# A change to a kernel

A Trainium2 kernel in Tile for eight cores. Each change is traced through the code before it is run; then its result is given, and at the end why.

## The inputs

From the reference program:

~~~python
kernel_name = 'mk_sandwich_d1_jaxref_r4_c7c149'
~~~

The reference program's inputs, by name, type and shape, before any split over the cores:

~~~text
L0_attn_x: bfloat16 [2, 4096, 256]
L0_attn_rms_w: bfloat16 [256]
L0_attn_W_in: bfloat16 [256, 1024]
L0_attn_conv_w: bfloat16 [512, 1, 4]
L0_attn_conv_b: bfloat16 [512]
L0_attn_W_x: bfloat16 [512, 544]
L0_attn_W_dt: bfloat16 [512, 512]
L0_attn_A_log: bfloat16 [512, 16]
L0_attn_W_out: bfloat16 [512, 256]
L0_ffn_router_w1: bfloat16 [256, 128]
L0_ffn_router_w2: bfloat16 [128, 16]
L0_ffn_w1: bfloat16 [16, 256, 512]
L0_ffn_w2: bfloat16 [16, 256, 512]
L0_ffn_w3: bfloat16 [16, 512, 256]
~~~

## The kernel

This version passes the check below. Parts that the changes do not touch are left out, as marked.

~~~python
import numpy as np
import concourse.bass as bass
from concourse import mybir
from concourse.kernels.custom_comms.mesh import tile_mesh_allgather_device, tile_mesh_alltoall_device
BF = mybir.dt.bfloat16
F = mybir.dt.float32
U32 = mybir.dt.uint32
AL = mybir.AluOpType
ACT = mybir.ActivationFunctionType
AX = mybir.AxisListType
ET = mybir.EngineType
G8 = [list(range(8))]
NS = [128, 256, 256, 256, 128]
OF = [0, 128, 384, 640, 896]
NP = len(NS)
EPS = 1e-5
HC_POOL = (2, 5)
def input_shard_spec():
    ax = ("core_a", "core_b", "hbm")
    return {"L0_ffn_w1": (ax, None, None), "L0_ffn_w2": (ax, None, None), "L0_ffn_w3": (ax, None, None)}
def _tables():
    p = np.arange(128)
    e, R, s = p // 64, (p // 8) % 8, p % 8
    b = R // 4
    L = p // 32
    same = (L[:, None] == L[None, :])
# ... lines 27 to 30 left out
    of, n = np.array(OF)[k], np.array(NS)[k]
# ... lines 32 to 45 left out
    for c in range(8):
        for R_ in range(8):
            for e_ in range(2):
                for mine in range(2):
                    pc[c, 8 + (R_ * 2 + e_) * 2 + mine] = (R_, e_) < (c, mine)
    return cst, mats, pc, tail
def kernel(tc, ins, outs):
    nc = tc.nc
    V, S, P, T = nc.vector, nc.scalar, nc.gpsimd, nc.tensor
    I = {k.replace("L0_attn_", "").replace("L0_ffn_", ""): v for k, v in ins.items()}
# ... lines 56 to 66 left out
    with tc.sbuf_pool(name="c", bufs=1) as C, tc.tile_pool(name="ps", bufs=1, space=bass.MemoryType.PSUM) as PS, \
         tc.tile_pool(name="dr", bufs=1, space=bass.MemoryType.DRAM) as D, \
         tc.sbuf_pool(name="sm", bufs=1) as SM:
        wpool = tc.sbuf_pool(name="w", bufs=1)
        W = wpool.__enter__()
        def mm(name="mm"):
            return PS.tile([128, 512], F, name=name, tag="mm", bufs=2)
        def mb(name="mb"):
            return PS.tile([128, 512], F, name=name, tag="mb", bufs=1)
        order = tc.manual_schedule(engines={ET.Pool, ET.SP, ET.DVE})
        order.__enter__()
        xa = C.tile([128, 8, 256], BF, name="xa")
        xh = C.tile([12, 2, 256], BF, name="xh")
        nc.sync.dma_start(xa[:, 0], xf[bass.ds(base1, 128), :])
        nc.sync.dma_start(xh[0:3, 0], xf[bass.ds(hoff, 3), :])
        mats = C.tile([128, 4, 128], F, name="mats")
        S.dma_start(mats[:], mats_d[:, :].rearrange("p (a m) -> p a m", a=4))
        ident, same, tri, spread = (mats[:, i, :] for i in range(4))
        wxf = W.tile([128, 4, 512], BF, name="wxf", tag="u", bufs=3)
        S.dma_start(wxf[:], I["W_x"][:, 0:512].rearrange("(j p) m -> p j m", p=128))
        win = C.tile([128, 2, 1024], BF, name="win")
        S.dma_start(win[:], I["W_in"][:, :].rearrange("(k p) m -> p k m", p=128))
        wdt = W.tile([128, 4, 512], BF, name="wdt", tag="u", bufs=3)
        S.dma_start(wdt[:], I["W_dt"][:, :].rearrange("(j p) m -> p j m", p=128))
        wbc = C.tile([128, 4, 32], BF, name="wbc")
        cw = C.tile([128, 4, 4], BF, name="cw")
        rmsw = C.tile([128, 2], BF, name="rmsw")
        nc.sync.dma_start(rmsw[:], I["rms_w"][:].rearrange("(k p) -> p k", p=128))
        pc = C.tile([128, 40], F, name="pc")
# ... lines 96 to 98 left out
        def piece_base(k):
            return (base1 if NS[k] == 128 else base2) + 4 * OF[k]
        def load_x(k):
            o, n = OF[k] // 128, NS[k]
            nc.sync.dma_start(xa[:, o:o + n // 128], xf[bass.ds(piece_base(k), n), :].rearrange("(h p) d -> p h d", p=128))
        cb = C.tile([128, 4], BF, name="cb")
        nc.sync.dma_start(cb[:], I["conv_b"][:].rearrange("(j p) -> p j", p=128))
        load_x(1)
        for k in range(1, NP):
            nc.sync.dma_start(xh[3 * k - 3:3 * k, 1], xf[bass.ds(piece_base(k) - 3, 3), :])
        nc.sync.dma_start(wbc[:], I["W_x"][:, 512:544].rearrange("(j p) m -> p j m", p=128))
        ala = C.tile([64, 16], BF, name="ala")
        for j in range(4):
            o = nc.sync.snap(pid * 16 + j * 128)
            nc.sync.dma_start(ala[16 * j:16 * j + 16, :], I["A_log"][:, :][bass.ds(o, 16), :])
        for k in range(2, NP):
            load_x(k)
        wout = C.tile([128, 4, 256], BF, name="wout")
        rw1 = C.tile([128, 2, 128], BF, name="rw1")
        rw2 = C.tile([128, 16], BF, name="rw2")
        cst = C.tile([128, 8], F, name="cst")
        tl = C.tile([128, 52], F, name="tl")
        rw1f = C.tile([128, 2, 128], F, name="rw1f")
        rw2f = C.tile([128, 16], F, name="rw2f")
        wpr = C.tile([128, 2, 4, 512], F, name="wpr")
        winf = C.tile([128, 2, 512], F, name="winf")
        cwb = W.tile([128, 512, 4], BF, name="cwb", tag="hc", bufs=3)
        S.dma_start(cwb[:], I["conv_w"][:, :, :].rearrange("c o k -> (o c k)").unsqueeze(0).to_broadcast([128, 2048]).rearrange("p (c k) -> p c k", k=4))
        def mkwpr():
            for kt in range(2):
                for t in range(4):
                    (V if t % 2 else P).tensor_tensor(wpr[:, kt, t, :], win[:, kt, 0:512], cwb[:, :, t], AL.mult)
                V.tensor_copy(winf[:, kt, :], win[:, kt, 512:1024])
        def late_loads():
            nc.sync.dma_start(wout[:], I["W_out"][:, :].rearrange("(j p) m -> p j m", p=128))
            nc.sync.dma_start(rw1[:], I["router_w1"][:, :].rearrange("(k p) m -> p k m", p=128))
            nc.sync.dma_start(rw2[:], I["router_w2"][:, :])
            nc.sync.dma_start(cst[:], cst_d[:, :])
            nc.sync.dma_start(tl[:], tail_d[:, :])
            P.tensor_copy(rw1f[:], rw1[:])
            P.tensor_copy(rw2f[:], rw2[:])
        negh = C.tile([128, 16], F, name="negh")
        V.memset(negh[:], -0.5)
        mv = C.tile([128, 10, 2], F, name="mv")
        V.memset(mv[:], 1.0)
        rr = C.tile([128, 10], F, name="rr")
        ss = C.tile([128, 10], F, name="ss")
        nm = C.tile([128, 10], F, name="nm")
        sel = C.tile([128, 2, 8, 128], BF, name="sel")
        sel1 = C.tile([64, 8, 8], F, name="sel1")
        nA = C.tile([128, 8], F, name="nA")
        ysel = C.tile([128, 8, 2, 128], BF, name="ysel")
        nmask = C.tile([128, 16], F, name="nmask")
        V.memset(sel[:], 0.0)
        V.memset(ysel[:], 0.0)
        P.memset(sel1[:], 1.0)
        P.affine_select(sel1[:], sel1[:], pattern=[[-8, 8], [-1, 8]], compare_op=AL.is_equal, fill=0.0, base=0, channel_multiplier=1)
        P.memset(nmask[:], 1.0)
        P.affine_select(nmask[:], nmask[:], pattern=[[-8, 16]], compare_op=AL.is_ge, fill=0.0, base=0, channel_multiplier=1)
        P.affine_select(nmask[:], nmask[:], pattern=[[8, 16]], compare_op=AL.is_ge, fill=0.0, base=7, channel_multiplier=-1)
        V.tensor_copy(sel[0:64, 0].rearrange("c j (n d) -> c j n d", d=8), sel1[:].unsqueeze(2).to_broadcast([64, 8, 16, 8]))
        identb = C.tile([128, 128], BF, name="identb")
        V.tensor_copy(identb[:], ident)
        V.tensor_copy(sel[64:128, 1], sel[0:64, 0])
        def bn(dst, src, n):
            st = SM.tile([128, 6], F, name="st", tag="st", bufs=6)
            V.bn_stats(st[:n], src)
            V.bn_aggr(dst, st[:n])
        def col(i):
            return i + 1 if i else 0
        va = SM.tile([128, 10], F, name="va")
        def scales(c0, n):
            v_, m_ = va[:, c0:c0 + n], mv[:, c0:c0 + n, 1]
            r_, s_ = rr[:, c0:c0 + n], ss[:, c0:c0 + n]
            V.tensor_scalar(v_, m_, EPS, None, AL.add)
            P.tensor_tensor(r_, v_, negh[:, 0:n], AL.pow)
            yield
            V.tensor_tensor(v_, r_, r_, AL.mult)
            V.tensor_tensor(v_, v_, m_, AL.mult)
            V.tensor_scalar(v_, v_, EPS, None, AL.add)
            P.tensor_tensor(v_, v_, negh[:, 0:n], AL.pow)
            yield
            V.tensor_tensor(s_, v_, r_, AL.mult)
            V.scalar_tensor_tensor(nm[:, c0:c0 + n], mv[:, c0:c0 + n, 0], -1.0, s_, AL.mult, AL.mult)
        cwf = C.tile([128, 4, 4], F, name="cwf")
        rmsf = C.tile([128, 2], F, name="rmsf")
        rmsm = C.tile([128, 2], F, name="rmsm")
        cbf = C.tile([128, 4], F, name="cbf")
        diag = C.tile([128, 4, 4, 128], BF, name="diag")
        def mkdiag(j):
            for t in range(4):
                V.tensor_scalar(diag[:, j, t, :], identb[:], cwf[:, j, t:t + 1], None, AL.mult)
        wxt = W.tile([128, 4, 512], BF, name="wxt", tag="u", bufs=3)
        for kt in range(4):
            pt = PS.tile([128, 512], BF, name="ptx", tag="dp", bufs=3)
            for j in range(4):
                T.transpose(pt[:, j * 128:j * 128 + 128], wxf[:, j, kt * 128:kt * 128 + 128], identb[:])
            S.copy(wxt[:, kt, :], pt[:])
        wc = C.tile([128, 4, 512], BF, name="wc")
        def mkwc(j):
            pt = PS.tile([128, 512], F, name="pwc", tag="dp", bufs=3)
            for kt in range(4):
                T.matmul(pt[:], wxt[:, kt, j * 128:j * 128 + 128], wdt[:, kt, :], start=(kt == 0), stop=(kt == 3))
            S.copy(wc[:, j, :], pt[:])
        bn(mv[:, 0, :], xa[:, 0, :], 128)
        bn(mv[0:3, 1, :], xh[0:3, 0], 3)
        g = scales(0, 2)
        next(g)
        V.tensor_copy(rmsf[:], rmsw[:])
        V.tensor_scalar(rmsm[:], rmsf[:], pc[:, 0:1], None, AL.mult)
        next(g)
        V.tensor_copy(cwf[:], cw[:])
        mkdiag(0)
        for _ in g:
            pass
        hal = C.tile([128, 2, 15], F, name="hal")
        def halo(w):
            n, p0 = (3, 0) if w == 0 else (12, 3)
            c = 1 if w == 0 else 9
            xnh = C.tile([12, 256], F, name=f"xnh{w}")
            V.tensor_scalar(xnh[:n], xh[0:n, w], mv[0:n, c, 0:1], ss[0:n, c:c + 1], AL.subtract, AL.mult)
            yield
            ph = mb("ph")
            for kt in range(2):
                T.transpose(ph[:, kt * 12:kt * 12 + n], xnh[:n, kt * 128:kt * 128 + 128], ident[0:n, 0:n])
            yield
            rm = rmsm if w == 0 else rmsf
            for kt in range(2):
                V.tensor_scalar(hal[:, kt, p0:p0 + n], ph[:, kt * 12:kt * 12 + n], rm[:, kt:kt + 1], None, AL.mult)
            yield
        def late_consts():
            pa = PS.tile([128, 8, 16], F, name="pa", tag="mb", bufs=1)
            for j in range(8):
                T.matmul(pa[:, j, :], sel[0:64, 0, j, :], ala[:], start=True, stop=True)
            am = C.tile([128, 8, 16], F, name="am")
            V.tensor_tensor(am[:], pa[:], nmask[:].unsqueeze(1).to_broadcast([128, 8, 16]), AL.mult)
            V.tensor_reduce(nA[:], am[:], AX.X, AL.add)
            pt = PS.tile([128, 8, 64], BF, name="pt", tag="mb", bufs=1)
            for j in range(8):
                T.transpose(pt[:, j, :], sel[0:64, 0, j, :], identb[0:64, 0:64])
            V.tensor_copy(ysel[:, :, 0, 0:64], pt[:])
            V.tensor_copy(ysel[:, :, 1, 64:128], pt[:])
        hlast = C.tile([128, 8, 2], BF, name="hlast")
        lg = C.tile([16, 1024], F, name="lg")
        xalld = D.tile([8192, 256], BF, name="xalld")
        outf = out[:, :, :].rearrange("b t d -> (b t) d")
        st_ = {}
        def front(k):
            n, i0 = NS[k], OF[k] // 128
            nt = n // 128
            first = k == 0
            xn = W.tile([128, nt, 256], F, name="xn", tag="xn", bufs=2)
            for h in range(nt):
                c = col(i0 + h)
                if first:
                    V.tensor_scalar(xn[:, h, :], xa[:, i0 + h, :], mv[:, c, 0:1], ss[:, c:c + 1], AL.subtract, AL.mult)
                else:
                    S.activation(xn[:, h, :], xa[:, i0 + h, :], ACT.Identity, bias=nm[:, c:c + 1], scale=ss[:, c:c + 1])
            yield
            xnT = mm("xnT")[:, 0:2 * n].rearrange("p (k t) -> p k t", k=2)
# ... lines 259 to 262 left out
            xs = W.tile([128, 4, n], F, name="xs", tag="xs", bufs=1)
            xsh = W.tile([128, 4, n], BF, name="xsh", tag="xsh", bufs=1)
            xsl = W.tile([128, 4, n], BF, name="xsl", tag="xsl", bufs=1)
            sres = W.tile([128, 4, n], F, name="sres", tag="sres", bufs=3)
            st_["sres", k] = sres
            both = W.tile([128, 2, 4, n], BF, name="both", tag="both", bufs=2)
            if not first:
                for _ in front2(k, n, xnT, xs, xsh, xsl, sres, both):
                    yield
                return
            xhi = W.tile([128, 2, n + 4], BF, name="xhi", tag="xhi", bufs=2)
            xlo = W.tile([128, 2, n + 4], BF, name="xlo", tag="xlo", bufs=2)
# ... lines 275 to 282 left out
            ph_ = W.tile([128, 4, n + 4], BF, name="xph", tag="x2", bufs=2)
            pl_ = W.tile([128, 4, n + 4], BF, name="xpl", tag="x2", bufs=2)
            def w_in(dst, j, lo, hi):
                m = 0
                for xx in (xhi, xlo):
                    for kt in range(2):
                        T.matmul(dst, win[:, kt, j * 128:j * 128 + 128], xx[:, kt, lo:hi], start=(m == 0), stop=(m == 3))
                        m += 1
            def pre(j):
                pm = mm("pm")
                w_in(pm[:, 0:n + 3], j, 0, n + 3)
                return pm
            def hi_(j, pm):
                S.copy(ph_[:, j, 0:n + 3], pm[:, 0:n + 3])
            def lo_(j, pm):
                V.tensor_tensor(pl_[:, j, 0:n + 3], pm[:, 0:n + 3], ph_[:, j, 0:n + 3], AL.subtract)
            def conv(jj):
                pm = mm("cv")
                for j2 in range(2):
                    j = jj * 2 + j2
                    m = 0
                    for xx in (ph_, pl_):
                        for t in range(4):
                            T.matmul(pm[:, j2 * n:j2 * n + n], diag[:, j, t, :], xx[:, j, t:t + n], start=(m == 0), stop=(m == 7))
                            m += 1
                return pm
            def silu(jj, pm):
                for j2 in range(2):
                    j = jj * 2 + j2
                    S.activation(xs[:, j, :], pm[:, j2 * n:j2 * n + n], ACT.Silu, bias=cbf[:, j:j + 1])
            def split(jj):
                j = slice(2 * jj, 2 * jj + 2)
                (V if first else P).tensor_tensor(xsl[:, j, :], xs[:, j, :], xsh[:, j, :], AL.subtract)
            def xshc(jj):
                j = slice(2 * jj, 2 * jj + 2)
                (V.tensor_copy if first else S.copy)(xsh[:, j, :], xs[:, j, :])
            def res(jj):
                pm = mm("rs")
                for j2 in range(2):
                    w_in(pm[:, j2 * n:j2 * n + n], 4 + jj * 2 + j2, 3, n + 3)
                return pm
            def res_act(jj, pm):
                S.activation(sres[:, jj * 2:jj * 2 + 2, :], pm[:, 0:2 * n].rearrange("p (a t) -> p a t", a=2), ACT.Silu)
            def dtm(jj):
                pm = mm("dt")
                for j2 in range(2):
                    j = jj * 2 + j2
                    m = 0
                    for xx in (xsh, xsl):
                        for kt in range(4):
                            T.matmul(pm[:, j2 * n:j2 * n + n], wc[:, kt, j * 128:j * 128 + 128], xx[:, kt, :], start=(m == 0), stop=(m == 7))
                            m += 1
                return pm
            def dta(jj, pm):
                S.activation(both[:, 0, jj * 2:jj * 2 + 2, :], pm[:, 0:2 * n].rearrange("p (a t) -> p a t", a=2), ACT.Softplus)
            def dtx(jj):
                V.tensor_tensor(both[:, 1, jj * 2:jj * 2 + 2, :], both[:, 0, jj * 2:jj * 2 + 2, :], xsh[:, jj * 2:jj * 2 + 2, :], AL.mult)
# ... lines 340 to 362 left out
            c1 = conv(1)
            r0 = None if first else res(0)
            yield
            silu(1, c1)
            if not first:
                res_act(0, r0)
                r1 = res(1)
            yield
            xshc(1)
            if not first:
                res_act(1, r1)
            yield
# ... lines 375 to 384 left out
            bc = W.tile([32, n], BF, name="bc", tag="bc", bufs=2)
# ... lines 386 to 389 left out
            bcd = D.tile([32, 8, n], BF, name=f"bcd{k}")
# ... lines 391 to 396 left out
            bd = D.tile([2, 64, 8, n], BF, name=f"bd{k}")
            tile_mesh_alltoall_device(tc, bd[:], both[:], "R (S a) q j t -> S q (j a) R t", replica_groups=G8, stream="a")
            st_[k] = (bd, bcd)
            yield
            if first:
# ... lines 402 to 406 left out
        def front2(k, n, xnT, xs, xsh, xsl, sres, both):
            xc = W.tile([128, 2, n + 4], F, name="xc", tag="xc", bufs=2)
            for kt in range(2):
                S.activation(xc[:, kt, 3:n + 3], xnT[:, kt, :], ACT.Copy, scale=rmsf[:, kt:kt + 1])
            V.tensor_copy(xc[:, :, 0:3], hal[:, :, 3 * k:3 * k + 3])
            yield
            cv = []
            for jj in range(2):
                pm = mm("cv")
                cv.append(pm)
                for j2 in range(2):
                    j = jj * 2 + j2
                    for th in range(2):
                        for t in (2 * th, 2 * th + 1):
                            for kt in range(2):
                                T.matmul(pm[:, j2 * n:j2 * n + n], wpr[:, kt, t, j * 128:j * 128 + 128], xc[:, kt, t:t + n],
                                         start=(t == 0 and kt == 0), stop=(t == 3 and kt == 1))
                        if n == 256 or th:
                            yield
            for j in range(4):
                S.activation(xs[:, j, :], cv[j // 2][:, (j % 2) * n:(j % 2) * n + n], ACT.Silu, bias=cbf[:, j:j + 1])
            yield
            for jj in range(2):
                S.copy(xsh[:, 2 * jj:2 * jj + 2, :], xs[:, 2 * jj:2 * jj + 2, :])
            yield
            yield
            for jj in range(2):
                j = slice(2 * jj, 2 * jj + 2)
                P.tensor_tensor(xsl[:, j, :], xs[:, j, :], xsh[:, j, :], AL.subtract)
            yield
            pb = mm("bcp")
            m = 0
            for xx in (xsh, xsl):
                for kt in range(4):
                    T.matmul(pb[0:32, 0:n], wbc[:, kt, :], xx[:, kt, :], start=(m == 0), stop=(m == 7))
                    m += 1
            def dtm(jj, pm, j2):
                j = jj * 2 + j2
                m = 0
                for xx in (xsh, xsl):
                    for kt in range(4):
                        T.matmul(pm[:, j2 * n:j2 * n + n], wc[:, kt, j * 128:j * 128 + 128], xx[:, kt, :], start=(m == 0), stop=(m == 7))
                        m += 1
            d = [mm("dt")]
            dtm(0, d[0], 0)
            dtm(0, d[0], 1)
            yield
            bc = W.tile([32, n], BF, name="bc", tag="bc", bufs=2)
            S.copy(bc[:], pb[0:32, 0:n])
            d.append(mm("dt"))
            dtm(1, d[1], 0)
            dtm(1, d[1], 1)
            yield
            bcd = D.tile([32, 8, n], BF, name=f"bcd{k}")
            tile_mesh_allgather_device(tc, bcd[:], bc[:], "R n t -> S n R t", replica_groups=G8, stream="a")
            for jj in range(2):
                S.activation(both[:, 0, jj * 2:jj * 2 + 2, :], d[jj][:, 0:2 * n].rearrange("p (a t) -> p a t", a=2), ACT.Softplus)
            yield
            for jj in range(2):
                V.tensor_tensor(both[:, 1, jj * 2:jj * 2 + 2, :], both[:, 0, jj * 2:jj * 2 + 2, :], xsh[:, jj * 2:jj * 2 + 2, :], AL.mult)
            yield
            bd = D.tile([2, 64, 8, n], BF, name=f"bd{k}")
            tile_mesh_alltoall_device(tc, bd[:], both[:], "R (S a) q j t -> S q (j a) R t", replica_groups=G8, stream="a")
            st_[k] = (bd, bcd)
            yield
            rs_ = []
            for jj in range(2):
                pm = mm("rs")
                rs_.append(pm)
                for j2 in range(2):
                    j = jj * 2 + j2
                    for kt in range(2):
                        T.matmul(pm[:, j2 * n:j2 * n + n], winf[:, kt, j * 128:j * 128 + 128], xc[:, kt, 3:n + 3], start=(kt == 0), stop=(kt == 1))
                yield
            for jj in range(2):
                S.activation(sres[:, jj * 2:jj * 2 + 2, :], rs_[jj][:, 0:2 * n].rearrange("p (a t) -> p a t", a=2), ACT.Silu)
            yield
        SL = [(k, j) for k in range(NP) for j in range(8)]
        dxs, us, aa, hhs, hcs, kk = {}, {}, {}, {}, {}, {}
        def loads(k):
            n = NS[k]
            bd, bcd = st_[k]
            bb = W.tile([128, 8 * n], BF, name="bb", tag="bb", bufs=2)
            cc = W.tile([128, 8 * n], BF, name="cc", tag="cc", bufs=2)
            dts = W.tile([128, 4 * n], BF, name="dts", tag="dts", bufs=2)
            for b in range(2):
                nc.sync.dma_start(dts[64 * b:64 * b + 64, :], bd[0, :, 4 * b:4 * b + 4].rearrange("c r t -> c (r t)"))
            nc.sync.dma_start(bb[:], bcd[0:16].rearrange("n r t -> n (r t)").unsqueeze(1).to_broadcast([16, 8, 8 * n]))
            kk[k] = (bb, cc, dts)
        def load_cc(k):
            n = NS[k]
            nc.sync.dma_start(kk[k][1][:], st_[k][1][16:32].rearrange("n r t -> n (r t)").unsqueeze(1).to_broadcast([16, 8, 8 * n]))
        def load_dx(s):
            k, j = s
            n = NS[k]
            if j == 0:
                loads(k)
            dx = W.tile([128, 8 * n], BF, name="dx", tag="dx", bufs=3)
            nc.sync.dma_start(dx[:], st_[k][0][1, 8 * j:8 * j + 8].rearrange("d r t -> d (r t)").unsqueeze(0).to_broadcast([16, 8, 8 * n]))
            dxs[s] = dx
            if j == 0:
                load_cc(k)
        def mul_u(s):
            k, j = s
            n = NS[k]
            u = W.tile([128, 8 * n], BF, name="u", tag="u", bufs=3)
            (V if s == (0, 0) else P).tensor_tensor(u[:], dxs[s][:], kk[k][0][:], AL.mult)
            us[s] = u
        def decay(s, b):
            k, j = s
            L = 4 * NS[k]
            a = W.tile([128, L], F, name="a", tag="a", bufs=4)
            for q in range(L // 512):
                dp = PS.tile([128, 512], F, name="dp", tag="dp", bufs=3)
                T.matmul(dp[:], sel[:, b, j, :], kk[k][2][:, q * 512:q * 512 + 512], start=True, stop=True)
                S.activation(a[:, q * 512:q * 512 + 512], dp[:], ACT.Exp, scale=nA[:, j:j + 1])
            aa[s, b] = a
        def scan(s, b):
            k, j = s
            L = 4 * NS[k]
            if b == 0:
                hhs[s] = W.tile([128, 2 * L], BF, name="hh", tag="hh", bufs=3)
            V.tensor_tensor_scan(hhs[s][:, b * L:b * L + L], aa[s, b][:], us[s][:, b * L:b * L + L],
                                 0.0 if k == 0 else hlast[:, j, b:b + 1], AL.mult, AL.add)
        def keep(s):
            k, j = s
            if k < NP - 1:
                V.tensor_copy(hlast[:, j, :], hhs[s][:].rearrange("p (b t) -> p b t", b=2)[:, :, 4 * NS[k] - 1])
        def mul_c(s):
            k, j = s
            hcs[s] = W.tile([128, 8 * NS[k]], BF, name="hc", tag="hc", bufs=3)
            (P if j in HC_POOL else V).tensor_tensor(hcs[s][:], hhs[s][:], kk[k][1][:], AL.mult)
        def outp(s):
            k, j = s
            L = 4 * NS[k]
            if j == 0:
                st_["yp", k] = [PS.tile([128, 512], F, name=f"yp{b}", tag=f"yp{b}", bufs=1) for b in range(2)]
            yp = st_["yp", k]
            nq = L // 512
            for b in range(2):
                for q in range(nq):
                    T.matmul(yp[b][:], ysel[:, j, q, :], hcs[s][:, b * L + q * 512:b * L + q * 512 + 512],
                             start=(j == 0 and q == 0), stop=(j == 7 and q == nq - 1))
        def ycopy(k):
            n = NS[k]
            y64 = W.tile([64, 8, n], F, name="y64", tag="y64", bufs=1)
            w = 512 // n
            for b in range(2):
                for q in range(4 * n // 512):
                    r = 4 * b + w * q
                    S.copy(y64[:, r:r + w, :], st_["yp", k][b][64 * q:64 * q + 64, :].rearrange("p (a t) -> p a t", a=w))
            st_["y64", k] = y64
        def ysend(k):
            n = NS[k]
            yr = W.tile([128, 4, n], F, name="yr", tag="yr", bufs=1)
            tile_mesh_alltoall_device(tc, yr[:], st_["y64", k][:], "R (j a) S t -> S (R a) j t", sizes={"j": 4}, replica_groups=G8, stream="b")
            st_["y", k] = yr
        def ln_rstd(src, tag):
            m2 = SM.tile([128, 2], F, name="m2", tag="m2" + tag, bufs=4)
            bn(m2[:], src, 128)
            r2 = SM.tile([128, 1], F, name="r2", tag="r2" + tag, bufs=4)
            V.tensor_scalar(r2[:], m2[:, 1:2], EPS, None, AL.add)
            P.tensor_tensor(r2[:], r2[:], negh[:, 0:1], AL.pow)
            return m2, r2
        copies = []
        def dump(k):
            n = NS[k]
            for b in range(2):
                r0 = 8 * OF[k] + 4 * b * n
                cp = nc.sync.dma_start(out[b, 4 * OF[k]:4 * OF[k] + 4 * n, :], xalld[r0:r0 + 4 * n, :])
                copies.append(cp)
        def back(k):
            n, i0 = NS[k], OF[k] // 128
            nt = n // 128
            last = k == NP - 1
            yr = st_["y", k]
            yg = W.tile([128, 4, n], BF, name="yg", tag="yg", bufs=1)
            (V if last else P).tensor_tensor(yg[:], yr[:], st_["sres", k][:], AL.mult)
            yield
            if not last:
                yield
                yield
                yield
            po = mb("po")
            for h in range(nt):
                for kt in range(4):
                    T.matmul(po[:, h * 256:h * 256 + 256], yg[:, kt, h * 128:h * 128 + 128], wout[:, kt, :], start=(kt == 0), stop=(kt == 3))
            yield
            if not last:
                yield
                yield
            o = W.tile([128, nt, 256], F, name="o", tag="o", bufs=1)
            m2 = SM.tile([128, 2, 2], F, name="m2b", tag="m2b", bufs=2)
            r2 = SM.tile([128, 2], F, name="r2b", tag="r2b", bufs=2)
            nb = SM.tile([128, 2], F, name="nbb", tag="nbb", bufs=2)
            for h in range(nt):
                c = col(i0 + h)
                V.scalar_tensor_tensor(o[:, h, :], xa[:, i0 + h, :], rr[:, c:c + 1], po[:, h * 256:h * 256 + 256], AL.mult, AL.add)
            yield
            def stats(src, m2, r2):
                for h in range(nt):
                    bn(m2[:, h, :], src[:, h, :], 128)
                V.tensor_scalar(r2[:, 0:nt], m2[:, 0:nt, 1], EPS, None, AL.add)
            def power(r2):
                P.tensor_tensor(r2[:, 0:nt], r2[:, 0:nt], negh[:, 0:nt], AL.pow)
            def norm(dst, src, m2, r2, nb):
                if last:
                    for h in range(nt):
                        V.tensor_scalar(dst[:, h, :], src[:, h, :], m2[:, h, 0:1], r2[:, h:h + 1], AL.subtract, AL.mult)
                    return
                V.scalar_tensor_tensor(nb[:, 0:nt], m2[:, 0:nt, 0], -1.0, r2[:, 0:nt], AL.mult, AL.mult)
                for h in range(nt):
                    S.activation(dst[:, h, :], src[:, h, :], ACT.Identity, bias=nb[:, h:h + 1], scale=r2[:, h:h + 1])
            stats(o, m2, r2)
            yield
            if not last:
                yield
            power(r2)
            yield
            x1 = W.tile([128, nt, 256], F, name="x1", tag="x1", bufs=1)
            norm(x1, o, m2, r2, nb)
            yield
            if not last:
                yield
                yield
            V.tensor_tensor(x1[:], x1[:], xa[:, i0:i0 + nt, :], AL.add)
            yield
            xb = W.tile([128, nt, 256], BF, name="xb", tag="xb", bufs=2)
            S.copy(xb[:], x1[:])
            m3 = SM.tile([128, 2, 2], F, name="m3b", tag="m3b", bufs=2)
            r3 = SM.tile([128, 2], F, name="r3b", tag="r3b", bufs=2)
            nb3 = SM.tile([128, 2], F, name="nb3", tag="nb3", bufs=2)
            stats(x1, m3, r3)
            yield
            if not last:
                yield
            power(r3)
            yield
            xr = xalld[8 * OF[k]:8 * OF[k] + 8 * n, :].rearrange("(r t) d -> r t d", r=8)
            tile_mesh_allgather_device(tc, xr, xb[:], "R p h d -> S R (h p) d", replica_groups=G8, stream="c")
            yield
            x2 = W.tile([128, nt, 256], F, name="x2", tag="o", bufs=1)
            norm(x2, x1, m3, r3, nb3)
            yield
            x1T = mb("x1T")[:, 0:2 * n].rearrange("p (k t) -> p k t", k=2)
            for h in range(nt):
                for kt in range(2):
                    T.transpose(x1T[:, kt, h * 128:h * 128 + 128], x2[:, h, kt * 128:kt * 128 + 128], ident)
            yield
            x1c = W.tile([128, 2, n], F, name="x1c", tag="o", bufs=1)
            (V.tensor_copy if last else S.copy)(x1c[:], x1T)
            yield
            pm = mb("pr")
            for kt in range(2):
                T.matmul(pm[:, 0:n], rw1f[:, kt, :], x1c[:, kt, :], start=(kt == 0), stop=(kt == 1))
            yield
            hd = W.tile([128, n], F, name="hd", tag="hd", bufs=1)
            S.activation(hd[:], pm[:, 0:n], ACT.Silu)
            yield
            pm = mb("pl")
            T.matmul(pm[0:16, 0:n], rw2f[:], hd[:], start=True, stop=True)
            yield
            (V.tensor_copy if last else S.copy)(lg[:, OF[k]:OF[k] + n], pm[0:16, 0:n])
            if not last:
                dump(k)
            yield
        def step(g, m=1):
            for _ in range(m):
                if g is not None and next(g, "end") == "end":
                    return None
            return g
        def drain(g):
            while g is not None:
                g = step(g)
        def stats_rest():
            for i in (1, 2):
                bn(mv[:, col(i), :], xa[:, i, :], 128)
            bn(mv[0:12, 9, :], xh[:, 1], 12)
            yield
            for i in range(3, 8):
                bn(mv[:, col(i), :], xa[:, i, :], 128)
            for _ in scales(2, 8):
                yield
            yield
            for _ in halo(1):
                yield
        h0 = halo(0)
        f0 = front(0)
        f0 = step(f0)
        h0 = step(h0)
        mkwc(0)
        f0 = step(f0)
        h0 = step(h0)
        V.tensor_copy(cbf[:], cb[:])
        h0 = step(h0)
        f0 = step(f0)
        f0 = step(f0)
        mkdiag(1)
        f0 = step(f0)
        mkwc(1)
        f0 = step(f0)
        mkdiag(2)
        f0 = step(f0)
        mkdiag(3)
        f0 = step(f0)
        mkwc(2)
        f0 = step(f0)
        f0 = step(f0)
        f0 = step(f0)
        f0 = step(f0)
        mkwc(3)
        sr = stats_rest()
        while 0 not in st_:
            f0 = step(f0)
            if f0 is not None:
                sr = step(sr)
        late_consts()
        mkwpr()
        S.activation(nA[:], nA[:], ACT.Exp)
        V.tensor_scalar(nA[:], nA[:], -1.0, None, AL.mult)
        drain(sr)
        load_dx(SL[0])
        load_dx(SL[1])
        load_dx(SL[2])
        drain(f0)
        fr, bk = front(1), None
        fr = step(fr, 8)
        mul_u(SL[0])
        mul_u(SL[1])
        decay(SL[0], 0)
        decay(SL[0], 1)
        late_loads()
        prev, delayed = None, []
        for g, s in enumerate(SL):
            k, j = s
            nxt = SL[g + 1] if g + 1 < len(SL) else None
            def chores(nf, nb):
                nonlocal fr, bk
                fr = step(fr, nf)
                bk = step(bk, nb)
            if j == 1 and k > 0:
                bk = back(k - 1)
            if g + 3 < len(SL):
                while SL[g + 3][1] == 0 and SL[g + 3][0] not in st_:
                    fr = step(fr)
                load_dx(SL[g + 3])
            if g + 2 < len(SL):
                mul_u(SL[g + 2])
            scan(s, 0)
            if nxt:
                decay(nxt, 0)
            chores(1, 1)
            ready = [t for t in delayed]
            delayed = []
            for t in ready:
                outp(t)
            if prev is not None:
                mul_c(prev)
                if prev[1] in HC_POOL:
                    delayed.append(prev)
                else:
                    outp(prev)
                if prev[1] == 7:
                    ycopy(prev[0])
            chores(1, 1)
            scan(s, 1)
            if nxt:
                decay(nxt, 1)
            chores(1, 1)
            keep(s)
            chores(1, 1)
            if j == 0 and k > 0:
                ysend(k - 1)
            prev = s
            if j == 7:
                drain(bk)
                bk = None
                drain(fr)
                fr = front(k + 2) if k + 2 < NP else None
        mul_c(prev)
        outp(prev)
        ycopy(NP - 1)
        ysend(NP - 1)
        drain(back(NP - 1))
        order.__exit__(None, None, None)
        wpool.__exit__(None, None, None)
        wpool = tc.sbuf_pool(name="w2", bufs=1, reuse_waits="tile")
        W = wpool.__enter__()
        w1 = W.tile([128, 2, 2, 512], BF, name="w1")
        w2 = W.tile([128, 2, 2, 512], BF, name="w2")
        w3 = W.tile([128, 2, 4, 256], BF, name="w3")
        lgd = D.tile([2, 8, 1024], F, name="lgd")
        tile_mesh_alltoall_device(tc, lgd[:], lg[:], "R (S e) t -> S e R t", replica_groups=G8, stream="a")
        lt = W.tile([128, 128], F, name="lt")
        nc.sync.dma_start(lt[:], lgd[:].rearrange("e r (s f) -> (e r s) f", s=8))
        dump(NP - 1)
        for e in range(2):
            nc.sync.dma_start(w1[:, e], I["w1"][e].rearrange("(k p) f -> p k f", p=128))
            nc.sync.dma_start(w2[:, e], I["w2"][e].rearrange("(k p) f -> p k f", p=128))
            nc.sync.dma_start(w3[:, e], I["w3"][e].rearrange("(k p) f -> p k f", p=128))
        dat = W.tile([128, 136], F, name="dat")
        idx = W.tile([128, 64], U32, name="idx")
        io = W.tile([128, 256], F, name="io")
        P.iota(io[:], pattern=[[1, 256]], base=0, channel_multiplier=0, allow_small_or_imprecise_dtypes=True)
        iop = W.tile([128, 2], F, name="iop")
        P.iota(iop[:], pattern=[[128, 2]], base=0, channel_multiplier=1, allow_small_or_imprecise_dtypes=True)
        V.tensor_copy(dat[:, 129:131], cst[:, 0:2])
        lsel, smask, lone = tl[:, 0:4], tl[:, 4:36], tl[0:64, 36:52].rearrange("p (l m) -> p l m", l=4)
        t64a = W.tile([4, 200], F, name="t64a")
        lws, ca = [lt], None
        cas = [W.tile([4, 256], F, name=f"ca{i}") for i in range(7)]
        def cut(i):
            V.max(t64a[:, 8 * i:8 * i + 8], ca)
            if i < 7:
                V.match_replace(cas[i][:], t64a[:, 8 * i:8 * i + 8], ca, -3.0e38)
                return cas[i][:]
        for i in range(8):
            V.max(dat[:, 8 * i:8 * i + 8], lws[i][:])
            if i == 0:
                rh = W.tile([128, 32, 8], F, name="rh")
# ... lines 827 to 831 left out
            if i < 7:
                lw = W.tile([128, 128], F, name=f"lw{i}")
# ... lines 834 to 840 left out
        m8 = W.tile([64, 4, 8], F, name="m8")
        for l in range(4):
            V.max(m8[:, l, :], pv[0:64, 32 * l:32 * l + 32])
        xr_ = W.tile([64, 4, 136], F, name="xr_")
# ... lines 845 to 859 left out
        t64 = W.tile([4, 64], F, name="t64")
# ... lines 861 to 866 left out
        thr = W.tile([128, 1], F, name="thr")
        V.tensor_copy(thr[:], ps_[:, 63:64])
        V.tensor_scalar(dat[:, 131:132], ps_[:, 0:1], -1.0, None, AL.mult)
        cnt = W.tile([128, 1], F, name="cnt")
        junk = W.tile([128, 64], F, name="junk")
        V.tensor_scalar(junk[:], dat[:, 0:64], thr[:], 0.0, AL.is_ge, AL.add, accum_out=cnt[:])
        ex = W.tile([128, 128], F, name="ex")
        zp = W.tile([128, 1], F, name="zp")
        S.activation(ex[:], lt[:], ACT.Exp, bias=dat[:, 131:132], accum_out=zp[:])
        se = W.tile([128, 1], F, name="se")
# ... lines 877 to 880 left out
        en = W.tile([128, 1], F, name="en")
        V.tensor_tensor(en[:], dat[:, 128:129], cnt[:], AL.add)
        V.tensor_tensor(en[:], en[:], cst[:, 3:4], AL.min)
        p1 = W.tile([128, 256], F, name="p1")
        t1 = W.tile([128, 256], F, name="t1")
# ... lines 886 to 889 left out
        rd = W.tile([128, 1], F, name="rd")
        V.scalar_tensor_tensor(rd[:], pz[:, 0:1], 1e-9, se[:], AL.mult, AL.add)
        V.reciprocal(dat[:, 132:133], rd[:])
        ids = W.tile([128, 2], F, name="ids")
        idg = W.tile([128, 2], U32, name="idg")
        ido = W.tile([128, 2], F, name="ido")
        wgt = W.tile([128, 2], F, name="wgt")
        xg = W.tile([128, 2, 256], BF, name="xg")
        for e in range(2):
            pg = mm("pg")
            T.matmul(pg[:, 0:133], p1[:, e * 128:e * 128 + 128], dat[:, 0:133], start=True, stop=True)
            rs = SM.tile([128, 4], F, name="rs", tag="rs", bufs=2)
            V.tensor_tensor(rs[:, 0:1], iop[:, e:e + 1], pg[:, 128:129], AL.subtract)
            j1 = SM.tile([128, 64], F, name="j1", tag="j1", bufs=2)
# ... lines 904 to 910 left out
            zz = SM.tile([128, 2], F, name="zz", tag="zz", bufs=2)
# ... lines 912 to 914 left out
        ids8 = W.tile([128, 8, 2], F, name="ids8")
        tile_mesh_allgather_device(tc, ids8[:], ids[:], "R p e -> S p R e", replica_groups=G8, stream="a")
        rows = W.tile([128, 2, 256], BF, name="rows")
        lns = [ln_rstd(xg[:, e, :], "c") for e in range(2)]
        xT, g1, g2, ga, gv = {}, {}, {}, {}, {}
        for e in range(2):
            m2, r2 = lns[e]
            xl = W.tile([128, 256], F, name="xl", tag="xl", bufs=2)
# ... lines 923 to 926 left out
            xT[e] = W.tile([128, 2, 128], BF, name="xT", tag="xT", bufs=2)
            S.copy(xT[e][:], pt[:, 0:256].rearrange("p (k t) -> p k t", k=2))
        for e in range(2):
            g1[e] = PS.tile([128, 512], F, name="g1", tag="dp", bufs=3)
            g2[e] = PS.tile([128, 512], F, name="g2", tag=f"yp{e}", bufs=1)
# ... lines 932 to 935 left out
            ga[e] = W.tile([128, 512], F, name="ga", tag="ga", bufs=2)
            S.activation(ga[e][:], g1[e][:], ACT.Silu)
            gv[e] = W.tile([128, 4, 128], BF, name="gv", tag="gv", bufs=2)
            V.tensor_tensor(gv[e][:].rearrange("p f t -> p (f t)"), ga[e][:], g2[e][:], AL.mult)
        pe = PS.tile([128, 512], F, name="pe", tag="dp", bufs=3)
# ... lines 941 to 944 left out
        rows8 = W.tile([128, 8, 2, 256], BF, name="rows8")
        tile_mesh_allgather_device(tc, rows8[:], rows[:], "R p e d -> S p R e d", replica_groups=G8, stream="a")
        idb = W.tile([128, 2, 128], F, name="idb")
# ... lines 948 to 951 left out
        idr = W.tile([128, 256], F, name="idr")
        V.tensor_copy(idr[:], pi[:, 0:256])
        pcb = W.tile([128, 32], BF, name="pcb")
        V.tensor_copy(pcb[:], pc[:, 8:40])
        mt = W.tile([128, 8, 2, 256], BF, name="mt")
# ... lines 957 to 968 left out
        iou = W.tile([128, 2], U32, name="iou")
        V.tensor_copy(iou[:], ido[:])
        ido8 = W.tile([128, 8, 2], U32, name="ido8")
        tile_mesh_allgather_device(tc, ido8[:], iou[:], "R p e -> S p R e", replica_groups=G8, stream="b")
        its = []
        for R in range(8):
            for e in range(2):
                it = W.tile([128, 1], U32, name=f"it{R}{e}")
                S.copy(it[:], ido8[:, R, e:e + 1])
                its.append(it)
        fin = [W.tile([128, 256], BF, name=f"fin{e}") for e in range(2)]
        scat = []
        for e in range(2):
# ... lines 982 to 988 left out
            cf = W.tile([128, 256], F, name="cf", tag="cf", bufs=2)
            V.tensor_scalar(cf[:], pf[:, 0:256], m2[:, 0:1], r2[:], AL.subtract, AL.mult)
            V.tensor_tensor(fin[e][:], cf[:], xg[:, e, :], AL.add)
            fin8 = W.tile([128, 8, 256], BF, name=f"fin8{e}")
            tile_mesh_allgather_device(tc, fin8[:], fin[e][:], "R p d -> S p R d", replica_groups=G8, stream="c" if e else "a")
            for R in range(8):
                sc = P.indirect_dma_start(out=outf, out_offset=bass.IndirectOffsetOnAxis(ap=its[R * 2 + e][:], axis=0), in_=fin8[:, R, :], in_offset=None,
# ... lines 996 to 998 left out
                for c_ in copies:
                    tc.add_manual_dep(sc.ins, c_.ins.name, mybir.DependencyInfo(mybir.DependencyClass.Sync, mybir.DependencyReason.DATA), reason="rows written before")
# ... lines 1001 to 1003 left out
~~~

## The check

Each version is built for the chip and then run in the instruction-level simulator with its race detector on. The run must end, and the outputs must be finite and agree with the reference within bounds. A version can fail by a data race, a semaphore race, a deadlock, NaN or inf, wrong values, a read of memory that it has not written, or a refusal by the build. The simulator fills memory that was never written with NaN and refuses most reads of bytes that still belong to an earlier tile. Tile gives a tile its slot at its first write; tiles of one tag take their slots in the order in which the code first writes them, while other ready work may be reordered; a deadlock over slots is found when the kernel is built.

## Change 1, to the kernel above

~~~diff
--- before.py
+++ after.py
@@ -127,8 +127,8 @@
         def mkwpr():
             for kt in range(2):
                 for t in range(4):
-                    (V if t % 2 else P).tensor_tensor(wpr[:, kt, t, :], win[:, kt, 0:512], cwb[:, :, t], AL.mult)
-                V.tensor_copy(winf[:, kt, :], win[:, kt, 512:1024])
+                    P.tensor_tensor(wpr[:, kt, t, :], win[:, kt, 0:512], cwb[:, :, t], AL.mult)
+                P.tensor_copy(winf[:, kt, :], win[:, kt, 512:1024])
         def late_loads():
             nc.sync.dma_start(wout[:], I["W_out"][:, :].rearrange("(j p) m -> p j m", p=128))
             nc.sync.dma_start(rw1[:], I["router_w1"][:, :].rearrange("(k p) m -> p k m", p=128))
@@ -165,7 +165,7 @@
             V.bn_stats(st[:n], src)
             V.bn_aggr(dst, st[:n])
         def col(i):
-            return i + 1 if i else 0
+            return i + 2 if i else 0
         va = SM.tile([128, 10], F, name="va")
         def scales(c0, n):
             v_, m_ = va[:, c0:c0 + n], mv[:, c0:c0 + n, 1]
@@ -214,7 +214,7 @@
         hal = C.tile([128, 2, 15], F, name="hal")
         def halo(w):
             n, p0 = (3, 0) if w == 0 else (12, 3)
-            c = 1 if w == 0 else 9
+            c = 1 if w == 0 else 2
             xnh = C.tile([12, 256], F, name=f"xnh{w}")
             V.tensor_scalar(xnh[:n], xh[0:n, w], mv[0:n, c, 0:1], ss[0:n, c:c + 1], AL.subtract, AL.mult)
             yield
@@ -433,7 +433,7 @@
             for jj in range(2):
                 j = slice(2 * jj, 2 * jj + 2)
                 P.tensor_tensor(xsl[:, j, :], xs[:, j, :], xsh[:, j, :], AL.subtract)
-            yield
+                yield
             pb = mm("bcp")
             m = 0
             for xx in (xsh, xsl):
@@ -595,6 +595,7 @@
             if not last:
                 yield
                 yield
+                yield
             o = W.tile([128, nt, 256], F, name="o", tag="o", bufs=1)
             m2 = SM.tile([128, 2, 2], F, name="m2b", tag="m2b", bufs=2)
             r2 = SM.tile([128, 2], F, name="r2b", tag="r2b", bufs=2)
@@ -623,6 +624,8 @@
                 yield
             power(r2)
             yield
+            if not last:
+                yield
             x1 = W.tile([128, nt, 256], F, name="x1", tag="x1", bufs=1)
             norm(x1, o, m2, r2, nb)
             yield
@@ -678,18 +681,20 @@
         def drain(g):
             while g is not None:
                 g = step(g)
-        def stats_rest():
+        def stats_next():
             for i in (1, 2):
                 bn(mv[:, col(i), :], xa[:, i, :], 128)
-            bn(mv[0:12, 9, :], xh[:, 1], 12)
-            yield
+            bn(mv[0:12, 2, :], xh[:, 1], 12)
+            for _ in scales(2, 3):
+                yield
+            yield
+            for _ in halo(1):
+                yield
+        def stats_rest():
             for i in range(3, 8):
                 bn(mv[:, col(i), :], xa[:, i, :], 128)
-            for _ in scales(2, 8):
-                yield
-            yield
-            for _ in halo(1):
-                yield
+            for _ in scales(5, 5):
+                pass
         h0 = halo(0)
         f0 = front(0)
         f0 = step(f0)
@@ -702,39 +707,46 @@
         f0 = step(f0)
         f0 = step(f0)
         mkdiag(1)
+        mkwpr()
         f0 = step(f0)
         mkwc(1)
+        sr = step(stats_next())
         f0 = step(f0)
         mkdiag(2)
         f0 = step(f0)
         mkdiag(3)
+        sr = step(sr)
         f0 = step(f0)
         mkwc(2)
         f0 = step(f0)
-        f0 = step(f0)
-        f0 = step(f0)
+        sr = step(sr)
+        f0 = step(f0)
+        sr = step(sr)
+        f0 = step(f0)
+        sr = step(sr)
         f0 = step(f0)
         mkwc(3)
-        sr = stats_rest()
+        late_consts()
+        drain(sr)
+        f0 = step(f0)
+        f0 = step(f0)
+        f0 = step(f0)
+        fr, bk = front(1), None
         while 0 not in st_:
             f0 = step(f0)
-            if f0 is not None:
-                sr = step(sr)
-        late_consts()
-        mkwpr()
+            fr = step(fr) if 0 not in st_ else fr
+        stats_rest()
         S.activation(nA[:], nA[:], ACT.Exp)
         V.tensor_scalar(nA[:], nA[:], -1.0, None, AL.mult)
-        drain(sr)
         load_dx(SL[0])
         load_dx(SL[1])
         load_dx(SL[2])
         drain(f0)
-        fr, bk = front(1), None
-        fr = step(fr, 8)
         mul_u(SL[0])
         mul_u(SL[1])
         decay(SL[0], 0)
         decay(SL[0], 1)
+        fr = step(fr, 4)
         late_loads()
         prev, delayed = None, []
         for g, s in enumerate(SL):
@@ -745,6 +757,7 @@
                 fr = step(fr, nf)
                 bk = step(bk, nb)
             if j == 1 and k > 0:
+                drain(bk)
                 bk = back(k - 1)
             if g + 3 < len(SL):
                 while SL[g + 3][1] == 0 and SL[g + 3][0] not in st_:
@@ -779,10 +792,9 @@
                 ysend(k - 1)
             prev = s
             if j == 7:
-                drain(bk)
-                bk = None
                 drain(fr)
                 fr = front(k + 2) if k + 2 < NP else None
+        drain(bk)
         mul_c(prev)
         outp(prev)
         ycopy(NP - 1)
~~~

### Trace

1. The hunks, in order.
   - `mkwpr`: all products and both `winf` copies go to `P`; touches `wpr`, `winf`, `win`, `cwb` (tag "hc").
   - `col`: i=1..7 now gives 3..9; columns of `mv`, `rr`, `ss`, `nm`.
   - `halo`: for w=1 the column is 2, not 9.
   - `front2`: the `yield` moves inside the `xsl` loop, one extra yield.
   - `back`: one extra yield before `o` and one before `x1` when not last.
   - `stats_rest` is split into `stats_next` (cols 2..4, `halo(1)`) and `stats_rest` (cols 5..9).
   - Prologue: `mkwpr`, `stats_next`, `late_consts` and `front(1)` start earlier; tags "mb", "mm", "xs", "xn" and others.
   - Main loop: `drain(bk)` moves from j==7 to j==1 of the next k, and once after the loop.

2. Operands of `mkwpr` on Pool. `wpr`, `win`, `cwb`, `winf` all come from `tc.sbuf_pool` pools, so no PSUM operand reaches GpSimd. Writes use distinct [kt, t] slices, and `win` and `cwb` are filled by loads issued earlier in the code. The operations are elementwise, so no partition crosses a core. Legal.

3. Do the statistics columns still match? `mv` has 10 columns: 0 for xa[0], 1 for the first halo, 2 for the second halo, 3..9 for xa[1..7]. `stats_next` fills `mv` at col(1)=3, col(2)=4 and 2 (partitions 0..11; the others keep 1.0 from `V.memset(mv[:], 1.0)`). `scales(2, 3)` covers 2, 3, 4. `stats_rest` fills 5..9, and `scales(5, 5)` covers 5..9. `front(1)` has OF/128 = 1 and nt = 2, so it reads columns 3 and 4; the last piece has i0 = 7, column 9. Each column is computed before its reader in code order, since `front(2)` is created only inside the main loop. `halo(1)` reads `mv` and `ss` at column 2. The numbering is consistent.

4. How far does `sr` stand when `late_consts()` is traced? The yields of `stats_next` are counted by hand. `scales` yields twice, giving yields 1 and 2. The plain `yield` after it is yield 3. `halo(1)` yields after `xnh` (4), after the transposes into `ph` (5) and after the writes of `hal` (6).
   The prologue steps it as follows: `sr = step(stats_next())` reaches yield 1; the step after `mkdiag(3)` reaches 2; the three steps between the `f0` steps after `mkwc(2)` reach 3, 4 and 5. Then come `f0 = step(f0)`, `mkwc(3)`, `late_consts()`, and only then `drain(sr)`.
   So at `late_consts()` the fifth yield has been passed: `ph = mb("ph")` has been written by `T.transpose(ph[:, kt * 12:kt * 12 + n], ...)`, and its readers have not yet been traced.

5. Can `pa` obtain a slot then? `mb` gives `PS.tile([128, 512], F, name=name, tag="mb", bufs=1)`, and `late_consts` opens with `pa = PS.tile([128, 8, 16], F, name="pa", tag="mb", bufs=1)`. Both have tag "mb" in the same pool with one slot. `ph` is first written before `pa` in the code, so it holds the only slot. `ph` can be released only after its last reader, `V.tensor_scalar(hal[:, kt, p0:p0 + n], ph[:, kt * 12:kt * 12 + n], rm[:, kt:kt + 1], None, AL.mult)`, which `drain(sr)` traces after all of `late_consts`.

6. Could the schedule run that reader early? `order = tc.manual_schedule(engines={ET.Pool, ET.SP, ET.DVE})` holds the vector engine to code order, and the block is still open here. In that order `V.tensor_tensor(am[:], pa[:], ...)` stands before the `hal` multiplies. The chain is: the matmul into `pa` needs the slot of `ph`; the slot needs the `hal` multiplies; these stand behind `am` on the vector engine; `am` needs the matmul into `pa`. That is a cycle. The second tile of `late_consts`, `pt` (also "mb"), repeats it through the two `ysel` copies.
   Could `pa` be written before `ph` instead, the tensor engine not being in the manual set? Tiles of one tag take slots in the code's order of first writes, so `ph` stays first. Nothing on the vector engine ahead of `am` frees the slot either.

7. Does the old version avoid this? There `late_consts()` ran after the loop `while 0 not in st_`, in which `sr` advanced only together with `f0`. How far it had come depends on left-out yields of `front`. The new order depends on no such count: the five steps of `sr` are all printed, and `sr` cannot end before yield 6.
   The left-out lines of `front` between the steps might also use "mb", but another tile there cannot free `ph` without its own readers.

8. `front(1)` overlapping `front(0)`. `xs`, `xsh` and `xsl` have bufs=1, and `front(1)` writes `xs` only through `S.activation(... ACT.Silu)` in `front2`. The remaining readers in `front(0)` lie partly in left-out lines, so the number of steps `fr` takes before `0 in st_` cannot be fixed here. The scalar engine is not held to code order, and no certain cycle follows from the printed lines.

9. The later `drain(bk)`. At k, j==1 the old generator is drained before `back(k - 1)` is made, so two `back` generators never interleave. The new `yr` (bufs=1) of `ysend(k - 1)` at j==0 needs only the read of the old `yr` in the first step of `back(k - 2)`, traced long before. `sres` has three slots and is read in that same first step. After the loop, `drain(bk)` precedes the last `ysend` and `back(NP - 1)`. This closes.

10. The extra yields in `front2` and `back` move only the interleaving point. The one in `front2` stands before `mm("bcp")`, so no "mm" tile is held across it. The one after `power(r2)` lies where `po` has already been read into `o`, and the one before `o` prolongs the holding of `po` in "mb" by a step, with only `back` itself using "mb" by then.

11. Weighing. The columns, operands and main-loop changes hold. The single "mb" slot is held by `ph` while `late_consts` asks for it, and the only readers that release it stand behind an instruction waiting on `pa` in the fixed vector-engine order. That holds on every schedule and is met at slot allocation, before any value is computed. The forecast is a deadlock, found when the kernel is built.

Verdict before the run: it deadlocks (chance of passing: 4 in 100).

### Result

The version deadlocked.

~~~text
concourse.bass_interp.DeadlockException: Deadlock detected!
Tile pa_442 (needed by I-443, InstMatmult from kernel.py::232) is waiting for a slot of tag 'mb' of pool 'ps' (bufs=1); all of that tag's slots are held by ph_416.
Tile dt_503 (needed by I-504, InstMatmult from kernel.py::333) is waiting for a slot of tag 'mm' of pool 'ps' (bufs=2); all of that tag's slots are held by bcp_471, dt_480.
If the tiles on a line above must be live at the same time, raise bufs= for their tag or give some of them another tag.
Core 0, ins I-444, InstMatmult from kernel.py::232 deadlocked waiting for instruction I-443, InstMatmult from kernel.py::232 to start in instruction I-444
Core 0, ins I-445, InstMatmult from kernel.py::232 deadlocked waiting for instruction I-443, InstMatmult from kernel.py::232 to start in instruction I-445
Core 0, ins I-447, InstMatmult from kernel.py::232 deadlocked waiting for instruction I-445, InstMatmult from kernels/tile_own_c
~~~

## Trying a fix

Steps 4 to 6 found it: `ph_416` is the second halo's `ph`, `pa_442` the first tile of `late_consts()`, I-443 its first matmul. `dt_503`, written later, is likely a consequence. The `hal` multiplies must precede `am` on `V`; draining `sr` first supplies that.

~~~diff
--- before.py
+++ after.py
@@ -727,6 +727,6 @@
         f0 = step(f0)
         mkwc(3)
+        drain(sr)
         late_consts()
-        drain(sr)
         f0 = step(f0)
         f0 = step(f0)
~~~

With the drain first, the last readers of `ph` stand ahead of `am` in vector order, so `pa`, then `pt`, can take the one "mb" slot. No tile, space or count changes. The remaining risk is the "mm" line: `bcp_471` and `dt_480` are held in `front(0)`, whose left-out readers likely wait behind `am`. The overlap of `front(1)` with `front(0)` may hide another cycle, but its printed readers run on the unordered scalar engine. A pass is likely. Chance of passing: 82 in 100.

The patched version passed the check.

The run confirms the reordering: with `drain(sr)` ahead of `late_consts()` the build finds an order and the simulator's check passes, though the patched version was not run on a chip. The patch cures the fault. It gives up only the tracing of `late_consts()` ahead of the `hal` multiplies. That `front(0)`'s readers in "mm" waited behind `am` was a guess at left-out lines, but the pass shows that the "mm" line needed no mending of its own. The remark that the printed readers of `front(1)` run on the scalar engine holds for its "mm" tiles only: the subtraction into `xsl` reads `xs` and `xsh` on `P`, and the product into `both` reads `xsh` on `V`, both held to code order.

## Why change 1 failed

The deciding rule comes from the code and the message: a tile that waits for a one-slot tag must not have its holder's last reader behind its own reader in a queue kept in code order. Before the change, `late_consts()` also stood ahead of `drain(sr)`. What protected it was how far the loop had taken `sr`, one step for each `f0` step that left `f0` unfinished; that count rests on yields not printed.

On a chip. The build stops while the instructions are being ordered, so no program exists and nothing reaches a chip.

The trace in hindsight. The forecast was right, and steps 4 to 6 decided it: the count of six yields with five steps taken holds, and the message names the same holder and waiter. Step 7 rested partly on left-out yields of `front`, which it said. Step 8 left the overlap of `front(0)` and `front(1)` open; the patched version keeps that overlap and passed, so the build found no slot cycle in it and the simulator found no fault in the values or the ordering for these inputs. The trace did not foresee the "mm" line, which went away with the first fault.

To carry over. When generators are re-interleaved around a helper that takes a slot of a tag whose slots may all be held, here a one-slot tag, count at that call which tiles the suspended generators have written but not yet read, and check whether their last readers stand, in a queue kept in code order, behind an instruction that waits for the helper's new tile.
